# A change to a kernel

A Trainium2 kernel in raw Bass. Each change is traced through the code before it is run; then its result is given, and at the end why.

## The inputs

The reference program's inputs, by name, type and shape:

~~~text
x: float32 [32, 32, 512]
itok_B_0_15: int32 [32]
itok_B_8_3872: int32 [32]
L0_cond_weights: float32 [16, 32, 32]
L0_ffn_router_w: float32 [512, 16]
L0_ffn_router_b: float32 [16]
L0_ffn_router_bias: float32 [16]
L0_ffn_ew1: float32 [16, 512, 128]
L0_ffn_eb1: float32 [16, 128]
L0_ffn_ew2: float32 [16, 512, 128]
L0_ffn_eb2: float32 [16, 128]
L0_ffn_ew3: float32 [16, 128, 512]
L0_ffn_eb3: float32 [16, 512]
L0_ffn_sw1: float32 [512, 256]
L0_ffn_sb1: float32 [256]
L0_ffn_sw2: float32 [512, 256]
L0_ffn_sb2: float32 [256]
L0_ffn_sw3: float32 [256, 512]
L0_ffn_sb3: float32 [512]
L1_cond_log_dt: float32 [32]
L1_cond_C: float32 [32, 64, 2]
L1_cond_log_A_real: float32 [32, 64]
L1_cond_A_imag: float32 [32, 64]
L1_cond_D: float32 [32]
L1_ffn_gate_w: float32 [512, 8]
L1_ffn_up_w: float32 [512, 1024]
L1_ffn_down_w: float32 [1024, 512]
L1_ffn_fc1_w: float32 [512, 256]
L1_ffn_fc2_w: float32 [256, 512]
L1_ffn_expert_w: float32 [256, 256]
L1_ffn_ln_gamma: float32 [512]
L1_ffn_ln_beta: float32 [512]
~~~

## The kernel

This version passes the check below. Parts that the changes do not touch are left out, as marked.

~~~python
import math
from contextlib import ExitStack
import concourse.bass as bass
import numpy as np
from concourse import mybir
F32 = mybir.dt.float32
F32R = mybir.dt.float32r
I32 = mybir.dt.int32
U32 = mybir.dt.uint32
ALU = mybir.AluOpType
ACT = mybir.ActivationFunctionType
AX = mybir.AxisListType
P = 128
MAGIC = 1.5 * 2.0 ** 23
BIG = 3.0e38
LN_EPS = 1e-5
PI_1 = 6.28125
PI_2 = float(np.float32(2 * math.pi - PI_1))
PI_SAFE = 3.1415925
FLOOR = 127 / 256
def adaln_ffn_program(nc, x, cond, length, cond_w, router_w, router_b, router_bias, ew1, eb1, ew2, eb2, ew3, eb3,
                      sw1, sb1, sw2, sb2, sw3, sb3, log_dt, c_param, log_a_real, a_imag, d_param,
                      gate_w, up_w, down_w, fc1_w, fc2_w, expert_w, ln_gamma, ln_beta, out):
    B, C, T = x.shape
    N = B * C
    NT = N // P
    KC = T // P
    BT = P // C
    HALF = N // 2
    TH = NT // 2
    E, _, INTER = ew1.shape
    SH = sw1.shape[1] // INTER
    G = SH + E
    K = 2
    NB = (K * N - E) // P + E
    ND = NB - E
    NSLOT = 32
    NG = 4
    INT1 = up_w.shape[1]
    JC = INT1 // P
    LAT = fc1_w.shape[1]
    LC = LAT // P
    NE1 = gate_w.shape[1]
    HN = a_imag.shape[1]
    NCOND = cond_w.shape[0]
    LI = 16
    LJ = T // LI
    NI = LI + 1
    NL = NI + LJ
    HT = C * HN // P
    PAD = P + T
    TS = 24
    TP = 6
    NCG = C // 4
    WCOLS = 2 * KC * INTER + T
    SCOLS = KC * SH * INTER
    YS = 4
    WARM = 3
    XGS = 4
    AHEAD = 7
    YOS = 4
    YBANK = (4, 5, 0, 1, 2, 3, 6, 7)
    B3BANK = (4, 5, 7)
    B3_EARLY = 6
    BHS = 3
    DYN = 4
    TOEP_STEPS = (19, 20, 25, 26)
    RING = 14
    CBANK = (7, 0, 1, 6)
    ACT_TILES = (1,)
    DVE_TILES = (0, 2, 3, 4, 5, 6, 7)
    assert NB == NSLOT - 1 and INTER == P and SH == 2 and 2 * HN == P and HT == LI and ND < E
    xrow = nc.dram_tensor("xrow", [N, T], F32).ap()
    ytok = nc.dram_tensor("ytok", [N * K, T], F32).ap()
    kpad = nc.dram_tensor("kpad", [C, PAD], F32).ap()
    base = 16512
    cursor = [base]
    def region(size):
        at = cursor[0]
        cursor[0] += size
        return [at]
    def at(reg, name, shape, dt=F32):
        width = int(np.prod(shape[1:])) * 4
        t = nc.alloc_sbuf_tensor_at(name, shape, dt, offset=reg[0])
        reg[0] += (width + 31) // 32 * 32
        return t
# ... lines 87 to 116 left out
    decay = at(r, "decay", [P, HT, NL])
    turns = at(r, "turns", [P, HT, NL])
    angle = at(r, "angle", [P, HT, NL])
    term = at(r, "term", [P, HT, NL])
    si_k = at(r, "si_k", [P, HT, NI])
    ci_k = at(r, "ci_k", [P, HT, NI])
    rre_k = at(r, "rre_k", [P, HT, 2, LJ])
    rim_k = at(r, "rim_k", [P, HT, 2, LJ])
    lre_k = at(r, "lre_k", [P, HT, LI])
    lim_k = at(r, "lim_k", [P, HT, LI])
    tmp_k = at(r, "tmp_k", [P, HT, LI])
    kout = at(r, "kout", [LI, C, LJ])
    assert r[0] <= ah_at + 2 * NT * T * 4
    r = [ah_at]
    sw3h = at(r, "sw3h", [P, SH * T], F32R)
    sw3l = at(r, "sw3l", [P, SH * T], F32R)
    hidh = at(r, "hidh", [P, 2 * SH, HALF], F32R)
    hidl = at(r, "hidl", [P, 2 * SH, HALF], F32R)
    assert r[0] <= ah_at + 2 * NT * T * 4
    r = [toep_at + (C - TS) * T * 4]
    dnh = at(r, "dnh", [P, JC, T], F32R)
# ... lines 138 to 167 left out
    before = at(early, "before", [P, E, E])
# ... lines 169 to 208 left out
    small = [cursor[0]]
# ... lines 210 to 249 left out
    mask = at(small, "mask", [P, T])
    spar = at(small, "spar", [P, 4, HT])
    sdt = at(small, "sdt", [P, C])
    sw = at(small, "sw", [P, 14, HT])
    dimh = at(small, "dimh", [P, HT], F32R)
    lvals = at(small, "lvals", [P, NL])
    lvali = at(small, "lvali", [P, NL], I32)
    lturn = at(small, "lturn", [P, NL])
    halfpi = at(small, "halfpi", [P, 1])
    drow = at(small, "drow", [1, C])
    top8 = at(small, "top8", [P, NT, 8])
    rsc = at(small, "rsc", [P, NT])
    stats = at(small, "stats", [P, NT, 6])
    mv = at(small, "mv", [P, NT, 2])
    std = at(small, "std", [P, NT])
    rstd = at(small, "rstd", [P, NT])
    nmr = at(small, "nmr", [P, NT])
    epst = at(small, "epst", [P, 1])
    assert small[0] <= nc.sbuf_usable_end, (small, nc.sbuf_usable_end)
    bank = [nc.alloc_psum_tensor(f"bank{i}", [P, 512], F32) for i in range(8)]
    ctx = ExitStack()
    def sem(name):
        return ctx.enter_context(nc.semaphore(name))
# ... lines 273 to 283 left out
    l1_in, ln_in, kz_in, kpad_in = (sem(s) for s in ("l1_in", "ln_in", "kz_in", "kpad_in"))
# ... lines 285 to 287 left out
    IDENT, TRI, PLACES, ORDER, LVALS = range(1, 6)
# ... lines 289 to 303 left out
    exps_ok, s4p_ok, s4a_ok, s4v_ok, lhs_ok, k_done, kout_ok = (sem(s) for s in (
        "exps_ok", "s4p_ok", "s4a_ok", "s4v_ok", "lhs_ok", "k_done", "kout_ok"))
    lenf_ok, b3z_ok = (sem(s) for s in ("lenf_ok", "b3z_ok"))
    warm_ok = sem("warm_ok")
    b3_done, b3_added = sem("b3_done"), sem("b3_added")
    b12_ok, ewt_ok = sem("b12_ok"), sem("ewt_ok")
    xt_done, u_ok, conv_done, y_ok, yt_done, yh_ok, yl_ok, uph_ok, upl_ok = (sem(s) for s in (
        "xt_done", "u_ok", "conv_done", "y_ok", "yt_done", "yh_ok", "yl_ok", "uph_ok", "upl_ok"))
    dnh_ok, dnl_ok, fch_ok, fcl_ok, m2_done, m2h_ok, m2l_ok, resid_ok = (sem(s) for s in (
        "dnh_ok", "dnl_ok", "fch_ok", "fcl_ok", "m2_done", "m2h_ok", "m2l_ok", "resid_ok"))
    DIM, DLO, COEF = 1, 2, 3
    SINE, COSINE, EXPS = 1, 2, 3
    DIM_HI, RECIP, DECAY, CLAMPED, FOLDED, MASKED, POWERS = range(1, 8)
    lgt_done, lgt_ok = (sem(s) for s in ("lgt_done", "lgt_ok"))
    top_ok, rsc_ok, up_done, rel_ok, sq_ok, sqh_ok, sql_ok = (sem(s) for s in (
        "top_ok", "rsc_ok", "up_done", "rel_ok", "sq_ok", "sqh_ok", "sql_ok"))
    dn_done, lat_done, lath_ok, latl_ok, rt_done, latf_ok, rscb_done, rscb_ok, var_ok = (sem(s) for s in (
        "dn_done", "lat_done", "lath_ok", "latl_ok", "rt_done", "latf_ok", "rscb_done", "rscb_ok", "var_ok"))
    std_ok, nmr_ok, norm_ok, fin_ok = (sem(s) for s in ("std_ok", "nmr_ok", "norm_ok", "fin_ok"))
    def wait(eng, s, v):
        if isinstance(v, int) and v <= 0:
            return
        eng.wait_ge(s, v)
    def f(ap):
        return ap.bitcast(F32)
    def by_head(ap):
        return ap.rearrange("p k (b h) -> p k h b", h=C)
# ... lines 331 to 334 left out
    def ring(n):
        return n if n < RING else n - RING if n < 2 * RING else n - 2 * RING + 8
    def weights_in(n):
        if n < RING:
            return ((st_in[0], 96), (st_in[1], 96), (st_in[3], 96), (st_in[2], 48))[n // 4]
        return dyn_in[(n - RING) % DYN], 48 * ((n - RING) // DYN + 1)
    def load_step(d):
        return d * 7 // 5 if d < RING else d + 8
    def toeplitz_pieces(h0, h1):
        if h0 >= TS:
            return (TS // TP,)
        return tuple(g for g in range(TS // TP) if h0 <= g * TP < h1)
    def split3(pe, dst, lhs, rhs, n_k, start=True, stop=True):
        for k in range(n_k):
            (lh, ll), (rh, rl) = lhs(k), rhs(k)
            pe.matmul(dst, lh, rh, start=(start and k == 0), stop=False)
            pe.matmul(dst, lh, rl, start=False, stop=False)
            mm = pe.matmul(dst, ll, rh, start=False, stop=(stop and k == n_k - 1))
        return mm
    def picked_matrices(eng, i):
        _, conds = nc.values_load_multi_w_load_instructions(condr[0:1, i * BT:(i + 1) * BT], engines=[eng.engine],
                                                            min_val=0, max_val=NCOND - 1, skip_runtime_bounds_check_because=
                                                            "the reference indexes its NCOND matrices with them")
        return conds
    def matrix(w, b, k):
        return bank[w][b * C:(b + 1) * C, :].rearrange("p (k d) -> p k d", d=C)[:, bass.ds(k, 1), :]
    def diagonal(i, b):
        return wbd[b * C:(b + 1) * C, i:i + 1, b * C:(b + 1) * C]
    block = ctx.enter_context(nc.Block())
    @block.sync
    def _(sp):
        def bcast(src, n):
            return bass.AP(tensor=src.tensor, offset=0, ap=[[0, P], [1, n]])
# ... lines 368 to 374 left out
        sp.dma_start(sdt[:, :], bcast(log_dt, C)).then_inc(s4_in, 16)
        for k, (sb_, eb_) in enumerate(((sb1, eb1), (sb2, eb2))):
            sp.dma_start(bstage[0:SH, k, :], sb_.rearrange("(s p) -> s p", p=P)).then_inc(bias_in, 16)
            sp.dma_start(bstage[SH:G, k, :], eb_).then_inc(bias_in, 16)
        for n, src in enumerate((sw1, sw2)):
            sp.dma_start(swraw[:, n, :], src.rearrange("(p k) m -> p (k m)", p=P)).then_inc(sraw_in, 16)
        sp.dma_start(sw3raw[:, :].rearrange("p (s n) -> p s n", s=SH),
                     sw3.rearrange("(s p) n -> p s n", p=P)).then_inc(l1_in, 16)
        sp.dma_start(gwraw[:, :, :], gate_w.rearrange("(k p) e -> p k e", p=P)).then_inc(l1_in, 16)
        sp.wait_ge(b3z_ok, 1)
        sp.dma_start(b3m[0:1, :], sb3.rearrange("(o n) -> o n", o=1)).then_inc(l1_in, 16)
        sp.dma_start(b3m[SH:G, :], eb3).then_inc(l1_in, 16)
        for j in range(BT):
            sp.dma_start(leni[j * B:(j + 1) * B, :], length.rearrange("(b o) -> b o", o=1)).then_inc(len_in, 16)
        sp.dma_start(drow[:, :], d_param.rearrange("(o n) -> o n", o=1)).then_inc(l1_in, 16)
        def static_pair(g, landed):
            dst = ew[:, 2 * g:2 * g + 2, :]
            for src, col in ((ew1, W1), (ew2, W2)):
                sp.dma_start(dst[:, :, col:col + KC * P],
                             src[2 * g:2 * g + 2].rearrange("e (p k) m -> p e (k m)", p=P)).then_inc(landed, 16)
            sp.dma_start(dst[:, :, W3], ew3[2 * g:2 * g + 2].rearrange("e p n -> p e n")).then_inc(landed, 16)
        sp.wait_ge(tr_done, 1)
        sp.dma_start(ewraw[:, :, :], expert_w.rearrange("(a p) m -> p a m", p=P)).then_inc(ew_in, 16)
        for g in range(4):
# ... lines 399 to 402 left out
        static_pair(6, st_in[2])
        sp.dma_start(fcraw[:, :, :], fc1_w.rearrange("(k p) l -> p k l", p=P)).then_inc(l1_in, 16)
        sp.dma_start(fc2raw[:, :, :], fc2_w.rearrange("(a p) n -> p a n", p=P)).then_inc(l1_in, 16)
        sp.wait_ge(c_done, 2 * SH)
        sp.wait_ge(bx_done, 2)
        for g in range(4, 6):
            static_pair(g, st_in[3])
        def toeplitz(dst, h0, n, g):
            sp.dma_start(toep[:, dst:dst + n, :],
                         bass.AP(tensor=kpad.tensor, offset=h0 * PAD, ap=[[1, P], [PAD, n], [1, T]]))\
                .then_inc(toep_in[g], 16)
        def load(d):
            n = RING + d
            if n < E:
                w1, w2, w3 = (src[n:n + 1] for src in (ew1, ew2, ew3))
            else:
                if n == E:
                    sp.wait_ge(eji_ok, 1)
                e = sp.value_load(eji[0:1, n - E:n - E + 1], min_val=0, max_val=E - 1)
                w1, w2, w3 = (src[bass.ds(e, 1)] for src in (ew1, ew2, ew3))
            wait(sp, dyn_in[d % DYN], 48 * (d // DYN))
            for src, col in ((w1, W1), (w2, W2)):
                sp.dma_start(ew[:, ring(n), col:col + KC * P], src.rearrange("o (p k) m -> p (o k m)", p=P))\
                    .then_inc(dyn_in[d % DYN], 16)
            sp.dma_start(ew[:, ring(n), W3], w3.rearrange("o p n -> (o p) n")).then_inc(dyn_in[d % DYN], 16)
        for n in range(NB):
            sp.wait_ge(yout_ok, n + 1)
            for d in range(NB - RING):
                if load_step(d) == n:
                    load(d)
            if n in TOEP_STEPS:
                g = TOEP_STEPS.index(n)
                if g == 0:
                    sp.wait_ge(kz_in, 16)
                    sp.wait_ge(kpad_in, 32)
                toeplitz(g * TP, g * TP, TP, g)
        for k in range(YOS):
            sp.wait_ge(ys_out[k], 16 * ((NB + YOS - 1 - k) // YOS))
        sp.wait_ge(bx_done, NB)
        for i in range(NT):
            wait(sp, comb_ok, K * (i - YS + 1))
            sp.dma_start(yg[:, i % YS, :, :], ytok[i * P * K:(i + 1) * P * K, :].rearrange("(p k) t -> p k t", k=K))\
                .then_inc(yg_in[i % YS], 16)
        sp.dma_start(upraw[:, :, :], up_w.rearrange("(k p) m -> p k m", p=P)).then_inc(up_in, 16)
        sp.wait_ge(y_done, NT)
        for dst, src in ((gam, ln_gamma), (bet, ln_beta)):
# ... lines 449 to 458 left out
    def _(pool):
        steps = [0]
        def link(ins):
            steps[0] += 1
            ins.then_inc(pool_step, 1)
            pool.wait_ge(pool_step, steps[0])
        link(pool.memset(ident[:, :], 0.0))
# ... lines 466 to 484 left out
        link(pool.tensor_tensor(w[DEN], w[X1], w[X2], ALU.add))
        pool.tensor_tensor(w[DIM_], ai, w[DT], ALU.mult).then_inc(s4p_ok, 1)
        link(pool.iota(mask[:, :].bitcast(I32), pattern=[[1, T]], base=0, channel_multiplier=0))
        link(pool.tensor_copy(mask[:, :], mask[:, :].bitcast(I32)))
# ... lines 489 to 498 left out
        link(pool.memset(zrow[:, :], 0.0))
        pool.dma_start(kpad[:, T:PAD], zrow[:, :]).then_inc(kz_in, 16)
        pool.wait_ge(s4v_ok, DIM_HI)
        pool.tensor_tensor(w[DLO_], w[DIM_], f(dimh[:, :]), ALU.subtract).then_inc(s4p_ok, 1)
        def gather(n):
            wait(pool, bx_done, n - XGS + 1)
            pool.indirect_dma_start(xg[:, n % XGS, :], None, xrow,
                                    bass.IndirectOffsetOnAxis(ap=tokx[:, n:n + 1].bitcast(U32), axis=0),
                                    bounds_check=N - 1, oob_is_err=False).then_inc(xg_in[n % XGS], 16)
        def scatter(n):
            pool.wait_ge(yout_ok, n + 1)
            pool.indirect_dma_start(ytok, bass.IndirectOffsetOnAxis(ap=dstx[:, n:n + 1].bitcast(U32), axis=0),
                                    yout[:, n % YOS, :], None, bounds_check=K * N - 1, oob_is_err=False)\
                .then_inc(ys_out[n % YOS], 16)
        def move(lo, hi):
            for n in range(lo, hi):
                if n == 2:
                    pool.wait_ge(tok_ok, 2)
                if n < NB:
                    gather(n)
                if n >= AHEAD:
                    scatter(n - AHEAD)
# ... lines 521 to 523 left out
        move(0, 15)
        pool.wait_ge(s4v_ok, POWERS)
        er, ei = ci_k[:, :, LI], si_k[:, :, LI]
        link(pool.tensor_scalar(w[NR], er, -1.0, None, ALU.add))
# ... lines 528 to 532 left out
        link(pool.tensor_tensor(w[X2], ei, w[EA], ALU.mult))
        link(pool.tensor_tensor(w[X1], w[X1], w[X2], ALU.add))
        link(pool.tensor_tensor(w[QIN], w[X1], w[RDEN], ALU.mult))
        link(pool.tensor_tensor(w[X1], cre, w[QR], ALU.mult))
        link(pool.tensor_tensor(w[X2], cim, w[QIN], ALU.mult))
        link(pool.tensor_tensor(w[CR], w[X1], w[X2], ALU.add))
        link(pool.tensor_tensor(w[X1], cre, w[QIN], ALU.mult))
        link(pool.tensor_tensor(w[X2], cim, w[QR], ALU.mult))
        pool.tensor_tensor(w[CIN], w[X1], w[X2], ALU.subtract).then_inc(s4p_ok, 1)
        move(15, 22)
        pool.wait_ge(kout_ok, 2)
        link(pool.tensor_tensor(kout[0:1, :, LJ - 1], kout[0:1, :, LJ - 1], drow[:, :], ALU.add))
        pool.dma_start(kpad[:, 0:T - LJ].rearrange("h (i j) -> i h j", j=LJ), kout[1:LI, :, :]).then_inc(kpad_in, 16)
        pool.dma_start(kpad[:, T - LJ:T].rearrange("h (i j) -> i h j", j=LJ), kout[0:1, :, :]).then_inc(kpad_in, 16)
        move(22, NB + AHEAD)
        for j in range(JC):
            pool.wait_ge(dnh_ok, j + 1)
            pool.tensor_tensor(dnl[:, j, :], dnraw[:, j, :], f(dnh[:, j, :]), ALU.subtract).then_inc(dnl_ok, 1)
        pool.wait_ge(fch_ok, 1)
        pool.tensor_tensor(fcl[:, :, :], fcraw[:, :, :], f(fch[:, :, :]), ALU.subtract).then_inc(fcl_ok, 1)
        pool.wait_ge(ln_in, 32)
        pool.wait_ge(xt_done, NT)
        for i in range(NT):
            pool.tensor_tensor(acc[:, i, :], acc[:, i, :], bet[:, :], ALU.add).then_inc(resid_ok, 1)
    @block.scalar
    def _(act):
        def bcast(src, n):
            return bass.AP(tensor=src.tensor, offset=0, ap=[[0, P], [1, n]])
# ... lines 561 to 564 left out
        def x_row(i):
            act.wait_ge(mixr_done, i + 1)
            act.activation(xstage[:, i, :].rearrange("p (k q) -> p k q", k=KC),
                           bank[2 * (i % 3) + 1][:, :].rearrange("p (q k) -> p k q", k=KC), ACT.Copy).then_inc(xst_ok, 1)
            if i % 2:
                act.wait_ge(xst_ok, i + 1)
                act.dma_start(xrow[(i - 1) * P:(i + 1) * P, :].rearrange("(i p) t -> p i t", p=P),
                              xstage[:, i - 1:i + 1, :]).then_inc(xrow_out[i // 2 % 2], 16)
        def ltr_copy(p):
            act.wait_ge(lgt_done, p + 1)
            s = slice(p % 2 * HALF // 2, (p % 2 + 1) * HALF // 2)
            act.activation(ltr[:, p // 2, s], bank[6 + p % 2][0:2 * E, 0:HALF // 2], ACT.Copy).then_inc(lgt_ok, 1)
        def split_hi(n):
            act.wait_ge(sraw_in, 32)
            act.activation(swh[:, n, :], swraw[:, n, :], ACT.Copy).then_inc(swh_ok, 1)
        act.wait_ge(router_in, 48)
        act.activation(rwc[:, :, 0:E], rwraw[:, :, :], ACT.Copy).then_inc(rw_ok, 1)
        act.wait_ge(cond_in, 16)
        act_conds = [(i, picked_matrices(act, i)) for i in ACT_TILES]
        act.wait_ge(wall_done, 2)
        act.wait_ge(wbd_ok, 1)
        for i, conds in act_conds:
            for b in range(BT):
                act.activation(diagonal(i, b), matrix(7, b, conds[b]), ACT.Copy).then_inc(wbd2_ok, 1)
        x_row(0)
        for i in range(NT):
# ... lines 591 to 612 left out
        act.wait_ge(tr_done, 2)
        act.activation(b12[:, :, :], bank[3][:, 0:2 * G].rearrange("p (k g) -> p k g", k=2), ACT.Copy).then_inc(b12_ok, 1)
        act.wait_ge(soft_in, 1)
        act.activation(w1t[:, :, :], w1t[:, :, :], ACT.Exp).then_inc(soft_out, 1)
# ... lines 617 to 619 left out
        def shared_silu(u):
            act.wait_ge(a_done, u + 1)
            wait(act, hid_ok, u - 1)
            act.activation(silu[:, u % 2, :], bank[4 + u % 2][:, :], ACT.Silu, bias=b12[:, 0, u % 2:u % 2 + 1])\
                .then_inc(silu_ok, 1)
        act.wait_ge(b12_ok, 1)
        def gates_copy(j):
            act.wait_ge(gt_done, j + 1)
            act.activation(gt[:, j * HALF:(j + 1) * HALF], bank[4 + j][0:G, :], ACT.Copy).then_inc(gt_ok, 1)
        for u in range(4):
            shared_silu(u)
        for j in range(2):
            gates_copy(j)
        def x_copy(n):
            act.wait_ge(bx_done, n + 1)
            wait(act, bh_done, n - 1)
            act.activation(xt[:, n % 2, :, :], bank[n % 2][:, :].rearrange("p (k n) -> p k n", k=KC), ACT.Copy)\
                .then_inc(xt_ok, 1)
# ... lines 638 to 640 left out
        for n in range(NB):
# ... lines 642 to 649 left out
            if n == 1:
                act.wait_ge(l1_in, 16 * 7)
                act.activation(gwc[:, :, 0:NE1], gwraw[:, :, :], ACT.Copy).then_inc(gw_ok, 1)
            if n == 6:
                act.wait_ge(s4v_ok, FOLDED)
                act.activation(angle[:, :, :], angle[:, :, :], ACT.Sin).then_inc(s4a_ok, 1)
                act.activation(term[:, :, :], term[:, :, :], ACT.Sin, bias=halfpi[:, :], scale=-1.0).then_inc(s4a_ok, 1)
            if n == 7:
                act.activation(decay[:, :, :], decay[:, :, :], ACT.Exp, scale=-1.0).then_inc(s4a_ok, 1)
            if n == 16:
                for j in range(2):
                    act.wait_ge(k_done, j + 1)
                    act.activation(kout[:, j * LI:(j + 1) * LI, :],
                                   bank[4 + j][0:LI, :].rearrange("p (h j) -> p h j", j=LJ), ACT.Copy, scale=2.0)\
                        .then_inc(kout_ok, 1)
            if n == 21:
                act.wait_ge(kpad_in, 32)
                act.wait_ge(l1_in, 16 * 7)
                act.activation(sw3h[:, :], sw3raw[:, :], ACT.Copy).then_inc(swh_ok, 1)
            if n in (22, 23):
                q = n - 22
                act.activation(hidh[:, 2 * q:2 * q + 2, :], hid[:, 2 * q:2 * q + 2, :], ACT.Copy).then_inc(hidh_ok, 1)
        for i in range(NT):
            act.wait_ge(xt_done, i + 1)
            act.activation(u_t[:, :, :, BT * i:BT * i + BT].rearrange("p h k b -> p k b h"),
                           bank[YBANK[i]][:, :].rearrange("p (k b h) -> p k b h", k=KC, b=BT), ACT.Copy).then_inc(u_ok, 1)
        act.wait_ge(up_in, 16)
        act.wait_ge(by_done, NB)
        for k in range(KC):
            act.activation(uph[:, k, :], upraw[:, k, :], ACT.Copy).then_inc(uph_ok, 1)
        for g in range(NCG):
            act.wait_ge(yt_done, g + 1)
            act.activation(by_head(ah[:, :, :])[:, :, 4 * g:4 * g + 4],
                           bank[3 + g % 3][:, :].rearrange("p (k h b) -> p k h b", k=KC, h=4), ACT.Copy).then_inc(yh_ok, 1)
            if g >= NCG - 2:
                act.wait_ge(conv_done, TS // 4)
                act.wait_ge(dn_in, 16)
                for j in range((g - NCG + 2) * JC // 2, (g - NCG + 3) * JC // 2):
                    act.activation(dnh[:, j, :], dnraw[:, j, :], ACT.Copy).then_inc(dnh_ok, 1)
        for a in range(LC):
            act.wait_ge(m2_done, a + 1)
            act.activation(m2h[:, a, :], bank[6 + a][:, :], ACT.Copy).then_inc(m2h_ok, 1)
        act.activation(fch[:, :, :], fcraw[:, :, :], ACT.Copy).then_inc(fch_ok, 1)
        def std_of(i):
            act.wait_ge(var_ok, i + 1)
            act.activation(std[:, i:i + 1], mv[:, i, 1:2], ACT.Sqrt, bias=epst[:, :]).then_inc(std_ok, 1)
        def normalize(i):
            act.wait_ge(nmr_ok, i + 1)
            wait(act, fin_ok, i - TH + 1)
            act.activation(osum[:, i % TH, :], bank[i % TH][:, :], ACT.Identity, scale=rstd[:, i:i + 1],
                           bias=nmr[:, i:i + 1]).then_inc(norm_ok, 1)
        for q in range(2):
            for j in range(JC):
# ... lines 703 to 705 left out
                if v == JC - 2:
                    act.wait_ge(rscb_done, 1)
                    for k in range(2):
                        act.activation(rscb[:, k, :], bank[6 + k][:, :], ACT.Copy).then_inc(rscb_ok, 1)
                if j == JC - 1:
                    for a in range(LC):
                        act.wait_ge(latf_ok, LC * q + a + 1)
                        act.wait_ge(dnl_ok, JC)
                        wait(act, rt_done, q * TH)
                        act.activation(lath[:, a, :], latf[:, a, :], ACT.Copy).then_inc(lath_ok, 1)
                act.wait_ge(up_done, v + 1)
                wait(act, sq_ok, v - 1)
                act.activation(rel[:, v % 2, :], bank[4 + v % 2][:, :], ACT.Relu).then_inc(rel_ok, 1)
                act.wait_ge(sq_ok, v + 1)
                wait(act, dn_done, (v - 1) * TH)
                act.activation(sqh[:, v % 2, :], sq[:, v % 2, :], ACT.Copy).then_inc(sqh_ok, 1)
                if v == 0:
                    for h in range(2):
                        act.wait_ge(lgt_done, NT // 2 + h + 1)
                        act.activation(ltg[:, h, :], bank[h][0:2 * NE1, :], ACT.Copy).then_inc(lgt_ok, 1)
            if q == 0:
                std_of(0)
# ... lines 728 to 736 left out
    def _(dve):
        steps = [0]
        def link(ins):
            steps[0] += 1
            ins.then_inc(vec_step, 1)
            dve.wait_ge(vec_step, steps[0])
        tt = dve.tensor_tensor
        dve.memset(warm[:, :], 0.0).then_inc(warm_ok, 1)
        dve.memset(gates[:, 0:SH, :], 1.0).then_inc(gates_ok, 1)
        dve.memset(b3p[:, :], 0.0).then_inc(b3z_ok, 1)
        dve.memset(wbd[:, :, :], 0.0).then_inc(wbd_ok, 1)
        dve.wait_ge(wbd_ok, 1)
        dve.wait_ge(cond_in, 16)
        dve_conds = [(i, picked_matrices(dve, i)) for i in DVE_TILES]
        dve.memset(gtp[:, :], 0.0).then_inc(gates_ok, 1)
        dve.wait_ge(wall_done, 1)
        for i, conds in dve_conds:
            for b in range(BT):
                dve.tensor_copy(diagonal(i, b), matrix(6, b, conds[b])).then_inc(wbd_ok, 1)
        dve.wait_ge(const_ok, PLACES)
# ... lines 757 to 760 left out
        def split_lo(n):
            dve.wait_ge(swh_ok, n + 1)
            tt(swl[:, n, :], swraw[:, n, :], f(swh[:, n, :]), ALU.subtract).then_inc(swl_ok, 1)
        for i in range(NT):
# ... lines 765 to 767 left out
            if i == 5:
                split_lo(0)
                dve.wait_ge(s4p_ok, DIM)
                dve.tensor_copy(dimh[:, :], sw[:, 3, :]).then_inc(s4v_ok, 1)
                dve.reciprocal(sw[:, 6, :], sw[:, 5, :]).then_inc(s4v_ok, 1)
        split_lo(1)
        def tiles(ap, n):
            return ap.unsqueeze(2).broadcast_to([P, NT, n])
        def rows(ap, n):
            return ap.unsqueeze(1).broadcast_to([P, NT, n])
        dve.wait_ge(lg_done, 1)
# ... lines 779 to 781 left out
        def first_max(dst, src, tmp, n):
            link(dve.tensor_reduce(red[:, 0, :], src, AX.X, ALU.max))
            link(tt(tmp, src, tiles(red[:, 0, :], n), ALU.is_equal))
            link(tt(tmp, tmp, rows(desc[:, 0:n], n), ALU.mult))
            link(dve.tensor_reduce(red[:, 1, :], tmp, AX.X, ALU.max))
            link(tt(dst, tmp, tiles(red[:, 1, :], n), ALU.is_equal))
# ... lines 788 to 809 left out
        def add_y(i):
            dve.wait_ge(y_done, i + 1)
            tt(acc[:, i, :], bank[YBANK[i]][:, :], acc[:, i, :], ALU.add).then_inc(y_added, 1)
        def add_b3(i):
            dve.wait_ge(b3_done, i + 1)
            tt(acc[:, i, :], bank[B3BANK[i % len(B3BANK)]][:, :], acc[:, i, :], ALU.add).then_inc(b3_added, 1)
        def shared_hid(u):
            dve.wait_ge(c_done, u + 1)
            dve.wait_ge(silu_ok, u + 1)
            dve.scalar_tensor_tensor(hid[:, u, :], bank[CBANK[u]][:, :], b12[:, 1, u % 2:u % 2 + 1],
                                     silu[:, u % 2, :], ALU.add, ALU.mult).then_inc(hid_ok, 1)
# ... lines 821 to 831 left out
        OVER, FIRST, BASE = range(3)
# ... lines 833 to 845 left out
        def picked(dst, src):
            link(tt(w12t[:, :, :, :], oh[:, :, :, :], src.unsqueeze(1).broadcast_to([P, K, NT, E]), ALU.mult))
            link(dve.tensor_reduce(dst.rearrange("p k i -> p (k i)"), w12t[:, :, :, :].rearrange("p k i e -> p (k i) e"),
                                   AX.X, ALU.add))
# ... lines 850 to 853 left out
        def pairs(ap, n):
            return ap.rearrange("p k i -> p (k i)").unsqueeze(2).broadcast_to([P, K * NT, n])
# ... lines 856 to 890 left out
        def gate_low():
            dve.wait_ge(gw_ok, 1)
            tt(gwc[:, :, NE1:2 * NE1], gwraw[:, :, :], f(gwc[:, :, 0:NE1]), ALU.subtract).then_inc(gw_ok, 1)
        def hide_tail():
            dve.wait_ge(lenf_ok, 1)
            link(dve.tensor_scalar(mask[:, :], mask[:, :], lenf[:, 0:1], None, ALU.is_lt))
        def dynamic_bias():
            dve.wait_ge(ont_done, 1)
            dve.tensor_copy(m18[:, :], bank[4][0:G, 0:E]).then_inc(ont_ok, 1)
        def dynamic_bias_out():
            dve.wait_ge(bd_done, 1)
            dve.tensor_copy(b12d[:, :, :], bank[5][:, 0:2 * E].rearrange("p (k e) -> p k e", k=2)).then_inc(bd_ok, 1)
        dre, dim, dlo, cr, cin = (sw[:, k, :] for k in (2, 3, 4, 12, 13))
        def cols(ap, n=NL):
            return ap.unsqueeze(2).broadcast_to([P, HT, n])
        def ells(ap):
            return ap.unsqueeze(1).broadcast_to([P, HT, NL])
        def flat(t):
            return t[:, :, :].rearrange("p t l -> p (t l)")
        def s4_decay():
            dve.wait_ge(c_done, 4)
            dve.wait_ge(const_ok, LVALS)
            dve.wait_ge(s4p_ok, DLO)
            tt(decay[:, :, :], cols(dre), ells(lvals[:, :]), ALU.mult).then_inc(s4v_ok, 1)
        def s4_turns():
            link(tt(turns[:, :, :], cols(dim), ells(lturn[:, :]), ALU.mult))
        def s4_round():
            link(dve.tensor_scalar(turns[:, :, :], turns[:, :, :], MAGIC, -MAGIC, ALU.add, ALU.add))
        def s4_angle():
            link(tt(angle[:, :, :], cols(f(dimh[:, :])), ells(lvals[:, :]), ALU.mult))
        def s4_less(part):
            link(dve.scalar_tensor_tensor(flat(angle), flat(turns), -part, flat(angle), ALU.mult, ALU.add))
        def s4_low():
            link(tt(term[:, :, :], cols(dlo), ells(lvals[:, :]), ALU.mult))
        def s4_add_low():
            link(tt(angle[:, :, :], angle[:, :, :], term[:, :, :], ALU.add))
        def s4_clamp():
            dve.tensor_scalar(angle[:, :, :], angle[:, :, :], PI_SAFE, -PI_SAFE, ALU.min, ALU.max).then_inc(s4v_ok, 1)
            dve.wait_ge(s4v_ok, CLAMPED)
            dve.scalar_tensor_tensor(flat(term), flat(angle), -1.0, flat(angle), ALU.mult, ALU.max).then_inc(s4v_ok, 1)
        def s4_zero():
            link(dve.memset(rre_k[:, :, :, :], 0.0))
            dve.memset(rim_k[:, :, :, :], 0.0).then_inc(s4v_ok, 1)
            dve.wait_ge(s4v_ok, MASKED)
        def s4_powers():
            dve.wait_ge(s4a_ok, EXPS)
            link(tt(si_k[:, :, :], decay[:, :, 0:NI], angle[:, :, 0:NI], ALU.mult))
            tt(ci_k[:, :, :], decay[:, :, 0:NI], term[:, :, 0:NI], ALU.mult).then_inc(s4v_ok, 1)
            dve.wait_ge(s4v_ok, POWERS)
        def s4_rows(dst, src):
            for a in range(2):
                s = slice(a * HN, (a + 1) * HN)
                link(tt(dst[s, :, a, :], decay[s, :, NI:NL], src[s, :, NI:NL], ALU.mult))
        def s4_left(dst, a, b, op):
            link(tt(dst[:, :, :], cols(a, LI), ci_k[:, :, 0:LI], ALU.mult))
            link(tt(tmp_k[:, :, :], cols(b, LI), si_k[:, :, 0:LI], ALU.mult))
            tt(dst[:, :, :], dst[:, :, :], tmp_k[:, :, :], op).then_inc(lhs_ok, 1)
            dve.wait_ge(lhs_ok, 1 if dst is lre_k else 2)
        def s4_left_re():
            dve.wait_ge(s4p_ok, COEF)
            s4_left(lre_k, cr, cin, ALU.add)
        def s4_left_im():
            s4_left(lim_k, cin, cr, ALU.subtract)
        def y_copy(n):
            dve.wait_ge(by_done, n + 1)
            wait(dve, ys_out[n % YOS], 16 * (n // YOS))
            dve.tensor_copy(yout[:, n % YOS, :], bank[6 + n % 2][:, :]).then_inc(yout_ok, 1)
        for n in range(NB):
# ... lines 959 to 986 left out
            elif n == 6:
                hide_tail()
            elif n == 9:
                s4_powers()
                s4_rows(rre_k, term)
            elif n == 10:
                s4_rows(rim_k, angle)
            elif n == 12:
                s4_left_re()
            elif n == 13:
                s4_left_im()
            elif n == 22:
                dve.wait_ge(swh_ok, 3)
                tt(sw3l[:, :], sw3raw[:, :], f(sw3h[:, :]), ALU.subtract).then_inc(swl_ok, 1)
            elif n in (23, 24):
                q = n - 23
                dve.wait_ge(hidh_ok, q + 1)
                tt(hidl[:, 2 * q:2 * q + 2, :], hid[:, 2 * q:2 * q + 2, :], f(hidh[:, 2 * q:2 * q + 2, :]), ALU.subtract)\
                    .then_inc(hidl_ok, 1)
        y_copy(NB - 2)
        y_copy(NB - 1)
        dve.wait_ge(b3_added, NT)
        for i in range(NT - 2):
# ... lines 1010 to 1021 left out
        def y_lo(g):
            dve.wait_ge(yh_ok, g + 1)
            tt(by_head(al[:, :, :])[:, :, 4 * g:4 * g + 4],
               bank[3 + g % 3][:, :].rearrange("p (k h b) -> p k h b", k=KC, h=4),
               by_head(f(ah[:, :, :]))[:, :, 4 * g:4 * g + 4], ALU.subtract).then_inc(yl_ok, 1)
# ... lines 1027 to 1037 left out
        def gate_sums():
            dve.wait_ge(lg_done, 2)
            lgv = bank[2][:, 0:NT * 2 * NE1].rearrange("p (i r e) -> p i r e", r=2, e=NE1)
            link(dve.tensor_copy(lg1[:, :, :], lgv[:, :, 1, :]))
            tt(lg1[:, :, :], lgv[:, :, 0, :], lg1[:, :, :], ALU.add).then_inc(top_ok, 1)
        def moments(i):
            dve.wait_ge(rt_done, i + 1)
            link(dve.bn_stats(stats[:, i, :], bank[i % TH][:, :]))
            dve.bn_aggr(mv[:, i, :], stats[:, i, :]).then_inc(var_ok, 1)
        def scales(i):
            dve.wait_ge(std_ok, i + 1)
            link(dve.reciprocal(rstd[:, i:i + 1], std[:, i:i + 1]))
            dve.scalar_tensor_tensor(nmr[:, i:i + 1], mv[:, i, 0:1], -1.0, rstd[:, i:i + 1], ALU.mult, ALU.mult)\
                .then_inc(nmr_ok, 1)
        def centred(i):
            if i == TH:
                dve.wait_ge(fin_ok, TH)
            dve.wait_ge(var_ok, i + 1)
            dve.scalar_tensor_tensor(osum[:, i % TH, :], bank[i % TH][:, :], mv[:, i, 0:1], gam[:, :], ALU.subtract,
                                     ALU.mult).then_inc(norm_ok, 1)
        def scaled(i):
            dve.wait_ge(std_ok, i + 1)
            link(dve.reciprocal(rstd[:, i:i + 1], std[:, i:i + 1]))
            dve.wait_ge(norm_ok, i + 1)
            dve.wait_ge(resid_ok, i + 1)
            dve.scalar_tensor_tensor(acc[:, i, :], osum[:, i % TH, :], rstd[:, i:i + 1], acc[:, i, :], ALU.mult,
                                     ALU.add).then_inc(fin_ok, 1)
        def finish(i):
            o = osum[:, i % TH, :]
            dve.wait_ge(norm_ok, i + 1)
            if i == 0:
                dve.wait_ge(ln_in, 32)
            link(tt(o, o, gam[:, :], ALU.mult))
            dve.wait_ge(resid_ok, i + 1)
            tt(acc[:, i, :], o, acc[:, i, :], ALU.add).then_inc(fin_ok, 1)
# ... lines 1073 to 1119 left out
    def _(pe):
# ... lines 1121 to 1130 left out
        def transpose_mixed(i):
            pe.wait_ge(xst_ok, i + 1)
            wait(pe, al_ok, i - 2)
            for k in range(KC):
                mm = pe.transpose(bank[2 * (i % 3)][:, k * P:(k + 1) * P], xstage[:, i, k * P:(k + 1) * P], ident[:, :])
            mm.then_inc(mix_done, 1)
# ... lines 1137 to 1178 left out
        def logits_back(p):
            pe.wait_ge(lgt_ok, p + 1)
            for i in range(2 * p, 2 * p + 2):
                mm = pe.transpose(bank[5][:, i * 2 * E:(i + 1) * 2 * E], ltr[:, i // TH, i % TH * P:(i % TH + 1) * P],
                                  ident[0:2 * E, 0:2 * E])
            return mm
# ... lines 1185 to 1189 left out
        def logits(w, q, dst):
            for k in range(KC):
                for part in (ah, al):
                    mm = pe.matmul(dst, w[:, k, :], part[:, k, q * HALF:(q + 1) * HALF],
                                   start=(k == 0 and part is ah), stop=(k == KC - 1 and part is al))
            return mm
        def rank_products():
            pe.wait_ge(const_ok, TRI)
            pe.wait_ge(msk_ok, 1)
            wm = w2t[:, :, :].rearrange("p i e -> p (i e)")
            pe.matmul(bank[2][:, 0:NT * E], tri[:, :], wm, start=True, stop=True)
            pe.matmul(bank[2][:, NT * E:2 * NT * E], ones[:, :], wm, start=True, stop=True).then_inc(rank_done, 1)
        def token_list():
            pe.wait_ge(silu_ok, 3)
# ... lines 1204 to 1248 left out
        mm.then_inc(gt_done, 1)
        pe.wait_ge(l1_in, 16 * 7)
        def transpose_x(n):
            pe.wait_ge(xg_in[n % XGS], 16 * (n // XGS + 1))
            wait(pe, xt_ok, n - 1)
            for k in range(KC):
                mm = pe.transpose(bank[n % 2][:, k * P:(k + 1) * P], xg[:, n % XGS, k * P:(k + 1) * P], ident[:, :])
            mm.then_inc(bx_done, 1)
        def block_y(n):
            pe.wait_ge(bhid_ok, n + 1)
            wait(pe, yout_ok, n - 1)
            pe.matmul(bank[6 + n % 2][:, :], bhid[:, n % BHS, :], ew[:, ring(n), W3], start=True, stop=True)\
                .then_inc(by_done, 1)
# ... lines 1262 to 1264 left out
        def b3_term(i):
            pe.wait_ge(gt_ok, 2)
            wait(pe, b3_added, i - len(B3BANK) + 1)
            pe.matmul(bank[B3BANK[i % len(B3BANK)]][:, :], gtp[:, i * P:(i + 1) * P], b3p[:, :], start=True, stop=True)\
                .then_inc(b3_done, 1)
        pe.wait_ge(l1_in, 16 * 7)
        for i in range(B3_EARLY):
            b3_term(i)
# ... lines 1273 to 1276 left out
        for n in range(NB):
# ... lines 1278 to 1292 left out
                pe.transpose(bank[4][0:G, 0:E], onep[:, :], ident[0:E, 0:E]).then_inc(ont_done, 1)
            if n == 2:
                pe.wait_ge(ont_ok, 1)
                for k in range(2):
                    mm = pe.matmul(bank[5][:, k * E:(k + 1) * E], bstage[:, k, :], m18[:, :], start=True, stop=True)
                mm.then_inc(bd_done, 1)
            if n == 15:
                pe.wait_ge(bd_ok, 1)
                pe.wait_ge(lhs_ok, 2)
                for t in range(HT):
                    dst = bank[4 + t // 8][0:LI, t % 8 * 2 * LJ:(t % 8 + 1) * 2 * LJ]
                    pe.matmul(dst, lre_k[:, t, :], rre_k[:, t, :, :].rearrange("p a j -> p (a j)"), start=True, stop=False)
                    mm = pe.matmul(dst, lim_k[:, t, :], rim_k[:, t, :, :].rearrange("p a j -> p (a j)"), start=False, stop=True)
                    if t % 8 == 7:
                        mm.then_inc(k_done, 1)
        block_y(NB - 2)
        block_y(NB - 1)
        def y_product(i):
            q = i // TH
            s = slice(i % TH * P, (i % TH + 1) * P)
            dst = bank[YBANK[i]][:, :]
            for part in range(SH):
                w3 = slice(part * T, (part + 1) * T)
                mm = split3(pe, dst, lambda k: (hidh[:, 2 * q + part, s], hidl[:, 2 * q + part, s]),
                            lambda k: (sw3h[:, w3], sw3l[:, w3]), 1, start=(part == 0), stop=(part == SH - 1))
            mm.then_inc(y_done, 1)
        pe.wait_ge(l1_in, 16 * 7)
        pe.wait_ge(kout_ok, 2)
        pe.wait_ge(swl_ok, 3)
        pe.wait_ge(hidl_ok, 2)
        pe.wait_ge(xt_ok, NB)
        pe.wait_ge(bhid_ok, NB)
        for i in range(NT):
            if i == NT - 2:
                pe.wait_ge(yout_ok, NB)
            y_product(i)
        for i in range(NT):
# ... lines 1330 to 1334 left out
        def conv_group(g):
            h0 = 4 * g
            for piece in toeplitz_pieces(h0, h0 + 4):
                pe.wait_ge(toep_in[piece], 16)
            wait(pe, y_ok, g - 2)
            for k in range(KC):
                for j in range(4):
                    mm = pe.matmul(bank[g % 3][j * B:(j + 1) * B, 0:T - k * P], u_t[:, h0 + j, k, :],
                                   toep[:, (h0 + j) % TS, k * P:T], start=(k == 0), stop=(k == KC - 1))
            mm.then_inc(conv_done, 1)
        def conv_turn(g):
            pe.wait_ge(y_ok, g + 1)
            wait(pe, yl_ok, g - 2)
            for k in range(KC):
                mm = pe.transpose(bank[3 + g % 3][:, k * P:(k + 1) * P], ycv[:, g % 2, k * P:(k + 1) * P], ident[:, :])
            mm.then_inc(yt_done, 1)
# ... lines 1351 to 1363 left out
        def gates_back():
            pe.wait_ge(lgt_ok, NT // 2 + 2)
            for i in range(NT):
                mm = pe.transpose(bank[2][:, i * 2 * NE1:(i + 1) * 2 * NE1],
                                  ltg[:, i // TH, i % TH * P:(i % TH + 1) * P], ident[0:2 * NE1, 0:2 * NE1])
            mm.then_inc(lg_done, 1)
        def down_tile(v, i):
            q, j = v // JC, v % JC
            s = slice(i * P, (i + 1) * P)
            pe.wait_ge(sqh_ok, v + 1)
            pe.wait_ge(sql_ok, v + 1)
            pe.wait_ge(dnh_ok, j + 1)
            pe.wait_ge(dnl_ok, j + 1)
            if j == 0:
                wait(pe, norm_ok, (q - 1) * TH + i + 1)
            split3(pe, bank[i][:, :], lambda k: (sqh[:, v % 2, s], sql[:, v % 2, s]),
                   lambda k: (dnh[:, j, :], dnl[:, j, :]), 1, start=(j == 0), stop=False).then_inc(dn_done, 1)
        def latent(q):
            tok = slice(q * HALF, (q + 1) * HALF)
# ... lines 1383 to 1399 left out
        for q in range(2):
# ... lines 1401 to 1428 left out
            for i in range(TH):
                down_tile(q * JC + JC - 1, i)
                s = slice(i * P, (i + 1) * P)
                split3(pe, bank[i][:, :], lambda a: (lath[:, a, s], latl[:, a, s]),
                       lambda a: (m2h[:, a, :], m2l[:, a, :]), LC, start=False).then_inc(rt_done, 1)
    ctx.close()
_INS = ["x", "itok_B_0_15", "itok_B_8_3872", "L0_cond_weights", "L0_ffn_router_w", "L0_ffn_router_b",
# ... lines 1436 to 1439 left out
def kernel(**inputs):
# ... lines 1441 to 1444 left out
    for name in _INS:
        a = np.ascontiguousarray(inputs[name])
        arrays[f"in_{name}"] = a
        args.append(nc.dram_tensor(f"in_{name}", a.shape, mybir.dt.from_np(a.dtype), kind="ExternalInput").ap())
    res = nc.dram_tensor("out_0", inputs["x"].shape, F32, kind="ExternalOutput").ap()
# ... lines 1450 to 1453 left out
~~~

## The check

Each version is built for the chip and then run in the instruction-level simulator with its race detector on. The run must end, and the outputs must be finite and agree with the reference within bounds. A version can fail by a data race, a semaphore race, a deadlock, NaN or inf, wrong values, a read of memory that it has not written, or a refusal by the build. The simulator fills memory that was never written with NaN and refuses most reads of bytes that still belong to an earlier tile.

## Change 1, to the kernel above

~~~diff
--- before.py
+++ after.py
@@ -64,7 +64,9 @@
     B3_EARLY = 6
     BHS = 3
     DYN = 4
-    TOEP_STEPS = (19, 20, 25, 26)
+    TOEP_STEPS = (19, 25, 26, 27)
+    KQ = 4
+    KROWS = 32 * (KQ - 1) + 16
     RING = 14
     CBANK = (7, 0, 1, 6)
     ACT_TILES = (1,)
@@ -125,7 +127,7 @@
     lre_k = at(r, "lre_k", [P, HT, LI])
     lim_k = at(r, "lim_k", [P, HT, LI])
     tmp_k = at(r, "tmp_k", [P, HT, LI])
-    kout = at(r, "kout", [LI, C, LJ])
+    kout = at(r, "kout", [P, C // KQ, LJ])
     assert r[0] <= ah_at + 2 * NT * T * 4
     r = [ah_at]
     sw3h = at(r, "sw3h", [P, SH * T], F32R)
@@ -256,7 +258,7 @@
     lvali = at(small, "lvali", [P, NL], I32)
     lturn = at(small, "lturn", [P, NL])
     halfpi = at(small, "halfpi", [P, 1])
-    drow = at(small, "drow", [1, C])
+    drow = at(small, "drow", [P, C // KQ])
     top8 = at(small, "top8", [P, NT, 8])
     rsc = at(small, "rsc", [P, NT])
     stats = at(small, "stats", [P, NT, 6])
@@ -311,7 +313,7 @@
         "xt_done", "u_ok", "conv_done", "y_ok", "yt_done", "yh_ok", "yl_ok", "uph_ok", "upl_ok"))
     dnh_ok, dnl_ok, fch_ok, fcl_ok, m2_done, m2h_ok, m2l_ok, resid_ok = (sem(s) for s in (
         "dnh_ok", "dnl_ok", "fch_ok", "fcl_ok", "m2_done", "m2h_ok", "m2l_ok", "resid_ok"))
-    DIM, DLO, COEF = 1, 2, 3
+    DIM, DLO, COEF, SKIP = 1, 2, 3, 4
     SINE, COSINE, EXPS = 1, 2, 3
     DIM_HI, RECIP, DECAY, CLAMPED, FOLDED, MASKED, POWERS = range(1, 8)
     lgt_done, lgt_ok = (sem(s) for s in ("lgt_done", "lgt_ok"))
@@ -386,7 +388,7 @@
         sp.dma_start(b3m[SH:G, :], eb3).then_inc(l1_in, 16)
         for j in range(BT):
             sp.dma_start(leni[j * B:(j + 1) * B, :], length.rearrange("(b o) -> b o", o=1)).then_inc(len_in, 16)
-        sp.dma_start(drow[:, :], d_param.rearrange("(o n) -> o n", o=1)).then_inc(l1_in, 16)
+        sp.dma_start(drow[0:P:P // KQ, :], d_param.rearrange("(o n) -> o n", o=KQ)).then_inc(l1_in, 16)
         def static_pair(g, landed):
             dst = ew[:, 2 * g:2 * g + 2, :]
             for src, col in ((ew1, W1), (ew2, W2)):
@@ -430,11 +432,20 @@
             for d in range(NB - RING):
                 if load_step(d) == n:
                     load(d)
+            if n == TOEP_STEPS[0] - 1:
+                sp.wait_ge(s4p_ok, SKIP)
+                for q in range(KQ):
+                    rows = q * P // KQ
+                    heads = kpad[q * C // KQ:(q + 1) * C // KQ, :]
+                    sp.dma_start(heads[:, 0:T - LJ].rearrange("h (i j) -> i h j", j=LJ), kout[rows + 1:rows + LI, :, :])\
+                        .then_inc(kpad_in, 16)
+                    sp.dma_start(heads[:, T - LJ:T].rearrange("h (i j) -> i h j", j=LJ), kout[rows:rows + 1, :, :])\
+                        .then_inc(kpad_in, 16)
             if n in TOEP_STEPS:
                 g = TOEP_STEPS.index(n)
                 if g == 0:
                     sp.wait_ge(kz_in, 16)
-                    sp.wait_ge(kpad_in, 32)
+                    sp.wait_ge(kpad_in, 32 * KQ)
                 toeplitz(g * TP, g * TP, TP, g)
         for k in range(YOS):
             sp.wait_ge(ys_out[k], 16 * ((NB + YOS - 1 - k) // YOS))
@@ -539,12 +550,13 @@
         link(pool.tensor_tensor(w[X1], cre, w[QIN], ALU.mult))
         link(pool.tensor_tensor(w[X2], cim, w[QR], ALU.mult))
         pool.tensor_tensor(w[CIN], w[X1], w[X2], ALU.subtract).then_inc(s4p_ok, 1)
-        move(15, 22)
-        pool.wait_ge(kout_ok, 2)
-        link(pool.tensor_tensor(kout[0:1, :, LJ - 1], kout[0:1, :, LJ - 1], drow[:, :], ALU.add))
-        pool.dma_start(kpad[:, 0:T - LJ].rearrange("h (i j) -> i h j", j=LJ), kout[1:LI, :, :]).then_inc(kpad_in, 16)
-        pool.dma_start(kpad[:, T - LJ:T].rearrange("h (i j) -> i h j", j=LJ), kout[0:1, :, :]).then_inc(kpad_in, 16)
-        move(22, NB + AHEAD)
+        move(15, 20)
+        pool.wait_ge(kout_ok, 1)
+        for q in range(KQ):
+            row = kout[q * P // KQ:q * P // KQ + 1, :, LJ - 1]
+            ins = pool.tensor_tensor(row, row, drow[q * P // KQ:q * P // KQ + 1, :], ALU.add)
+        ins.then_inc(s4p_ok, 1)
+        move(20, NB + AHEAD)
         for j in range(JC):
             pool.wait_ge(dnh_ok, j + 1)
             pool.tensor_tensor(dnl[:, j, :], dnraw[:, j, :], f(dnh[:, j, :]), ALU.subtract).then_inc(dnl_ok, 1)
@@ -657,13 +669,11 @@
             if n == 7:
                 act.activation(decay[:, :, :], decay[:, :, :], ACT.Exp, scale=-1.0).then_inc(s4a_ok, 1)
             if n == 16:
-                for j in range(2):
-                    act.wait_ge(k_done, j + 1)
-                    act.activation(kout[:, j * LI:(j + 1) * LI, :],
-                                   bank[4 + j][0:LI, :].rearrange("p (h j) -> p h j", j=LJ), ACT.Copy, scale=2.0)\
-                        .then_inc(kout_ok, 1)
+                act.wait_ge(k_done, 1)
+                act.activation(kout[0:KROWS, :, :], bank[4][0:KROWS, 0:C // KQ * LJ].rearrange("p (h j) -> p h j", j=LJ),
+                               ACT.Copy, scale=2.0).then_inc(kout_ok, 1)
             if n == 21:
-                act.wait_ge(kpad_in, 32)
+                act.wait_ge(kpad_in, 32 * KQ)
                 act.wait_ge(l1_in, 16 * 7)
                 act.activation(sw3h[:, :], sw3raw[:, :], ACT.Copy).then_inc(swh_ok, 1)
             if n in (22, 23):
@@ -1299,12 +1309,14 @@
             if n == 15:
                 pe.wait_ge(bd_ok, 1)
                 pe.wait_ge(lhs_ok, 2)
-                for t in range(HT):
-                    dst = bank[4 + t // 8][0:LI, t % 8 * 2 * LJ:(t % 8 + 1) * 2 * LJ]
-                    pe.matmul(dst, lre_k[:, t, :], rre_k[:, t, :, :].rearrange("p a j -> p (a j)"), start=True, stop=False)
-                    mm = pe.matmul(dst, lim_k[:, t, :], rim_k[:, t, :, :].rearrange("p a j -> p (a j)"), start=False, stop=True)
-                    if t % 8 == 7:
-                        mm.then_inc(k_done, 1)
+                for m in range(HT // KQ):
+                    for lhs, rhs in ((lre_k, rre_k), (lim_k, rim_k)):
+                        for q in range(KQ):
+                            t = q * HT // KQ + m
+                            mm = pe.matmul(bank[4][q * P // KQ:q * P // KQ + LI, m * 2 * LJ:(m + 1) * 2 * LJ], lhs[:, t, :],
+                                           rhs[:, t, :, :].rearrange("p a j -> p (a j)"), start=(lhs is lre_k),
+                                           stop=(lhs is lim_k))
+                mm.then_inc(k_done, 1)
         block_y(NB - 2)
         block_y(NB - 1)
         def y_product(i):
@@ -1317,7 +1329,7 @@
                             lambda k: (sw3h[:, w3], sw3l[:, w3]), 1, start=(part == 0), stop=(part == SH - 1))
             mm.then_inc(y_done, 1)
         pe.wait_ge(l1_in, 16 * 7)
-        pe.wait_ge(kout_ok, 2)
+        pe.wait_ge(kout_ok, 1)
         pe.wait_ge(swl_ok, 3)
         pe.wait_ge(hidl_ok, 2)
         pe.wait_ge(xt_ok, NB)
~~~

### Trace

1. The diff, hunk by hunk.
- Constants: `TOEP_STEPS` becomes (19, 25, 26, 27), `KQ = 4`, `KROWS = 112`.
- `kout` goes from [16, C, LJ] to [P, C//KQ, LJ]. `drow` goes from [1, C] to [P, C//KQ].
- `SKIP = 4` is added as a level of `s4p_ok`.
- The `drow` load writes partitions 0, 32, 64, 96.
- SP takes over the kpad stores at n == 18 as eight DMAs on `kpad_in`, and the first Toeplitz waits for 128.
- Pool: `move(15, 20)`, `kout_ok` 1, four adds, one increment of `s4p_ok`, `move(20, ...)`.
- ACT: one copy of bank 4 rows 0:112, columns 0:256. At n == 21 it waits for `kpad_in` 128.
- PE: the kernel products go to four quadrants of bank 4 with one `k_done`. Later it waits for `kout_ok` 1.

2. Sizes. `HT == LI` gives HT = 16, so C = 32 with HN = 64. A [P, 512] bank holds T = 512 columns, and KC = 4. C//KQ = 8 heads, times LJ = 32, gives 256 columns. HT//KQ = 4 values of m, times 2*LJ = 64, gives 256 as well. The widths agree.

3. Head order in the products. For q = 0, m = 0: t = 0, destination `bank[4][0:16, 0:64]`. Middle, q = 2, m = 1: t = 2*16//4 + 1 = 9, destination [64:80, 64:128]. Last, q = 3, m = 3: t = 15, destination [96:112, 192:256]. Column a*32 + j within t is head 2t + a, and 2t + a = 8q + 2m + a, which is local head 2m + a of group q. The ACT view `p (h j)` gives the same index.

4. Does a `start` of one quadrant destroy another open group? The order is lre for q = 0..3, then lim for q = 0..3. Under the Trainium skill's PSUM page, the clearing covers the bank times the quadrants written, and each output occupies its own quadrant. Within a quadrant, m = 1 starts only after m = 0 has had its lim product. The clear touches bits, not data, so columns 0:64 survive. Starts 0, 32, 64, 96 are the legal column tiles, and all operands span K = 128 rows, so no two row tiles meet in the bank.

5. ACT reads rows 0:112, including 16:32, 48:64 and 80:96, which the new products leave alone. Are those NaN? `b3_term(0)` and `b3_term(3)` write `bank[B3BANK[0]]` = bank 4 with `gtp[:, i * P:(i + 1) * P]` as stationary operand, 128 rows by 512 columns, before the loop. The rows are written and finite. They sit earlier on PE than the matmul that increments `k_done`, and matmuls complete in order. The copies land in `kout` rows that no DMA reads.

6. Bank 4 against earlier readers. The `ont_done` transpose is read by `dynamic_bias`, and PE waits for `ont_ok`. Full-bank readers also covered the rows 0:16 that the old products wrote, so widening to other quadrants meets no reader that was not already met. The next printed writer, `y_product(0)` on bank 4, stands behind `kout_ok` 1, and one increment now exists. Bank 5 was last read by `dynamic_bias_out`, and `bd_ok` is waited for by PE. The placement of the last two b3 terms is left out.

7. `kout` now reaches partitions 16:127. Which owner holds those bytes? Its offset is ah_at + 4*3136 + 2*1088 + 2*4096 + 3*1024 = ah_at + 25984, 1024 bytes long, inside `al`. PE's reads of `al` belong to the router and shared products, before its n == 15 matmuls, and ACT writes after `k_done`. Afterwards `hidl` ends at 24576, below `kout`. The later `al` writes by `y_lo` follow ACT's `yh_ok`, itself after ACT's wait on `kpad_in` 128. No overlap is left open, and both tiles shrink in width.

8. The `drow` load: `drow[0:P:P // KQ, :]` is 0:128:32, four rows of 8, against `(o n) -> o n` with o = 4. The skill's DMA page warns against later dims that step partitions; here only dim 0 steps them. The exact-one-row rule of the SBUF page is for compute engines, and Pool reads `drow` one row at a time. Is it landed before Pool reads it? `l1_in` still has seven DMAs, ACT waits for 112 at n == 1, and Pool waits for ACT's `kout_ok` from n == 16.

9. The four Pool adds. Each takes [1, 8] at partitions 0, 32, 64, 96 and adds to j = 31 of row i = 0, which goes to kpad column T-LJ+31 = T-1, the old place. They touch disjoint rows, so no link is needed between them. Only the last increments `s4p_ok`. Could SP then read a row whose add is unfinished? The GPSIMD page warns that Q7 cores run apart, but completion needs all eight cores, and the queue is FIFO with each core taking instructions in turn. A core that answers the fourth has done its share of the first. The remaining risk is how strictly the race detector models the last write's landing.

10. `s4p_ok` levels: DIM 1, DLO 2, COEF 3, then SKIP 4, all from Pool in order. SKIP comes only after `kout_ok`, which follows `lhs_ok` 2 and thus DVE's COEF wait. No wait can be met by a foreign increment.

11. The SP stores. q = 0: `kout[1:16]` is [15, 8, 32] against heads 0:8, columns 0:480 as [15, 8, 32]. q = 3: rows 97:112 and 96:97, heads 24:32. Eight DMAs times 16 is 128 = 32*KQ, so both waits need the full total. The Toeplitz at 19 also waits for `kz_in`. ACT's write of `kout` reaches SP through Pool's wait.

12. Deadlock? Pool before `kout_ok`: n = 19 gathers after `bx_done` 16 and scatters block 12 after `yout_ok` 13. `y_copy(16)` needs scatter 12, already issued. `y_copy(17)` needs scatter 13, behind `kout_ok`. The copy of kout needs PE step 15 and ACT step 16, and DVE's `lhs_ok` from steps 12 and 13; `block_y(14)` at about step 16 needs `bhid_ok` 15 and `yout_ok` 13. X rows are gathered through 19. None of that requires `y_copy(17)`.

13. SP at n == 18 holds `yout_ok` 19 and issues load d = 13 (13*7//5 = 18) before the new wait; the next loads come at step 22. ACT at n == 21 now depends on `y_copy(18)`, which needs scatter 14, issued at Pool n = 21. The tail calls `y_copy(NB - 2)` and `y_copy(NB - 1)` put `y_copy(18)` at DVE step 20. The exact body lines are left out, yet that is before ACT's blocked point.

14. The Toeplitz groups 1, 2, 3 move from 20, 25, 26 to 25, 26, 27. All are later, so slots that were free remain free, and `conv_group` waits on `toep_in[piece]`.

15. Forecast. No fault is found on any schedule. The riskiest new access is the SP read of `kout` row 0 after a single increment on the last of four Pool adds, closed by `ins.then_inc(s4p_ok, 1)` with `sp.wait_ge(s4p_ok, SKIP)`. The stale rows read by ACT are closed by the full-height `b3_term` writes. The version is expected to pass.

Verdict before the run: it passes the check (chance of passing: 84 in 100).

### Result

The version failed with a data race.

~~~text
RaceCondition: Serialization hazard (Pool instruction with Q7 core 2 reading SBUF partitions 32-47 then Pool instruction with Q7 core 0 reading SBUF partitions 32-47): the earlier instruction completes at semaphore $105 >= 80 and engine Pool has only waited for $105 >= 64 when the current instruction issues; two Q7 cores both reading, or both writing, the same 16 SBUF partitions at the same time can corrupt data and hang the Pool engine (seen on trn2 hardware). Make the Pool engine wait for the earlier instruction's completion before it issues the current one.
Earlier instruction:
I-807 :  PL DMACopy out=[dt.float32@xg_120_set+1536:[[2048, 128], [1, 512]]] in=[dt.float32@xrow_set:[[512, 1024], [1, 512]], dt.uint32@tokx_163_set+19:[[32, 128], [1, 1]], R[Pool_val_1023_805]] queue=qPoolDynamic mode=Copy oob_is_err=False cce_op=AluOpType.bypass single_packet=False ant_dge_precooked=False  update:S[xg_in3]+=16
Current instruction:
I-814 :  PL TensorTensor out=[dt.float32@kout_76_set+8223:[[256, 1], [32, 8]]] in=[dt.float32@kout_76_set+8223:[[256, 1], [32, 8]], dt.float32@drow_177_set+256:[[8, 1], [1, 8]]] op=AluOpType.add 
~~~

## Trying a fix

The message pairs gather 19 (`tokx` column 19, slot 19 % 4 = 3, fifth use, so completion at 80) with the add at `kout` offset 8223 = 32 * 256 + 31, which is q = 1. Pool has waited only for 64. The gather reads partitions 32-47 with core 2. The add's operand starts at partition 32, so core 0 reads those partitions. The changed loop over `kout[q * P // KQ:q * P // KQ + 1, :, LJ - 1]` sets this off; q = 2 and 3 share the slip, as do neighbouring scatters and the gather that follows the adds. A repair must keep each core on its own partitions. One add from partition 0 over `KROWS` does so without waits on every outstanding transfer, but needs `drow` zero in the other rows, cleared before its load.

~~~diff
--- before.py
+++ after.py
@@ -384,5 +384,5 @@
                      sw3.rearrange("(s p) n -> p s n", p=P)).then_inc(l1_in, 16)
         sp.dma_start(gwraw[:, :, :], gate_w.rearrange("(k p) e -> p k e", p=P)).then_inc(l1_in, 16)
-        sp.wait_ge(b3z_ok, 1)
+        sp.wait_ge(b3z_ok, 2)
         sp.dma_start(b3m[0:1, :], sb3.rearrange("(o n) -> o n", o=1)).then_inc(l1_in, 16)
         sp.dma_start(b3m[SH:G, :], eb3).then_inc(l1_in, 16)
@@ -553,8 +553,6 @@
         move(15, 20)
         pool.wait_ge(kout_ok, 1)
-        for q in range(KQ):
-            row = kout[q * P // KQ:q * P // KQ + 1, :, LJ - 1]
-            ins = pool.tensor_tensor(row, row, drow[q * P // KQ:q * P // KQ + 1, :], ALU.add)
-        ins.then_inc(s4p_ok, 1)
+        row = kout[0:KROWS, :, LJ - 1]
+        pool.tensor_tensor(row, row, drow[0:KROWS, :], ALU.add).then_inc(s4p_ok, 1)
         move(20, NB + AHEAD)
         for j in range(JC):
@@ -755,4 +753,5 @@
         dve.memset(gates[:, 0:SH, :], 1.0).then_inc(gates_ok, 1)
         dve.memset(b3p[:, :], 0.0).then_inc(b3z_ok, 1)
+        dve.memset(drow[:, :], 0.0).then_inc(b3z_ok, 1)
         dve.memset(wbd[:, :, :], 0.0).then_inc(wbd_ok, 1)
         dve.wait_ge(wbd_ok, 1)
~~~

The single add starts at partition 0, so cores 0 to 6 touch the same partitions as in the gathers and scatters on both sides. ACT has written all 112 rows of `kout`; the extra rows gain zero. SP loads `drow` only after both DVE memsets, and its store waits for `SKIP`, which covers every changed row. New risks are an unseen user of `b3z_ok`, and a later fault in the SP stores or Toeplitz loads that the race hid. Chance of passing: 85 in 100.

The patched version passed the check.

The run confirms that the patched version passes in the simulator, though it was not run on a chip. The patch cures the fault: the add starts at partition 0, and the four-quadrant layout and the SP stores stay. Its memset and raised `b3z_ok` wait were not tested alone. "A repair must keep each core on its own partitions" is too strong: Pool waits before and after the adds could also separate the accesses. Nor must all the other `drow` rows be zero: no store reads rows 16:32, 48:64 and 80:96 of `kout`, so there `drow` need only be written and finite before the add reads it.

## Why change 1 failed

The deciding rule shows in the message: a Pool compute instruction counts its Q7 cores from the operand's start partition, and `pool.wait_ge(kout_ok, 1)` does not show that gather 19 has completed. The former add used `kout[0:1, ...]`, whose start at 0 kept core 0 on the partitions it also serves in a gather. A chip could be harmed too: this hazard is real on trn2.

The trace in hindsight. Step 9 went wrong. Among Pool instructions it compared the four adds only with each other: "They touch disjoint rows, so no link is needed between them", and "A core that answers the fourth has done its share of the first". All four run on core 0, so their order among themselves is sound, but the Pool instructions before them were never tested. Nor were those after: `gather(20)` follows with no Pool wait on the adds, so by the same rule it could meet them too (not run).

Step 12 met the neighbour, "n = 19 gathers after `bx_done` 16", and used it only for deadlock. No printed Pool wait covers that gather, and the new operands start at `q * P // KQ` = 32, 64, 96 where the old one started at 0. Step 8 noticed that Pool reads `drow` one row at a time without asking which core serves each row.

Step 15 named the SP read of `kout` as the riskiest access, while the Pool reads behind the unfinished gather were riskier. Its "No fault is found on any schedule" was therefore false, and so was step 9's claim that the only remaining risk was how the detector models "the last write's landing". The sizes in step 2 and the semaphore total in step 11 hold. The patched version keeps the add on Pool and changes its start and height.

To carry over. When the start partition of a Pool compute operand changes, map its Q7 cores from the new start. Look for two different cores that both read, or both write, the same 16 partitions. Check against every Pool instruction, gathers included, whose completion no wait has yet shown to Pool, and against those issued next before Pool waits for the new one.
